# A change to a kernel

A Trainium2 kernel in raw Bass. Each change is traced through the code before it is run; then its result is given, and at the end why.

## The inputs

The reference program's inputs, by name, type and shape:

~~~text
x: float32 [16, 256, 256]
ctx_1024: float32 [16, 120, 256]
mask_Bx1xSxS2_ik1: int32 [16, 1, 256, 120]
L0_attn_pos_emb: float32 [2048, 256]
L0_attn_global_memory: float32 [1, 64, 256]
L0_attn_conv_w: float32 [256, 256, 4]
L0_attn_conv_b: float32 [256]
L0_attn_gate_w: float32 [512, 256]
L0_attn_gate_b: float32 [256]
L0_attn_out_w: float32 [256, 256]
L0_attn_out_b: float32 [256]
L0_xattn_Wq: float32 [256, 256]
L0_xattn_Wk: float32 [256, 256]
L0_xattn_Wv: float32 [256, 256]
L0_xattn_Wo: float32 [256, 256]
L0_ffn_router_w: float32 [8, 256]
L0_ffn_w1: float32 [8, 512, 256]
L0_ffn_w2: float32 [8, 256, 512]
L0_ffn_w3: float32 [8, 512, 256]
~~~

## The kernel

This version passes the check below. Parts that the changes do not touch are left out, as marked.

~~~python
from contextlib import ExitStack
import numpy as np
import concourse.bass as bass
from concourse import mybir
F32 = mybir.dt.float32
BF16 = mybir.dt.bfloat16
I32 = mybir.dt.int32
U32 = mybir.dt.uint32
ALU = mybir.AluOpType
ACT = mybir.ActivationFunctionType
AX_X = mybir.AxisListType.X
P = 128
D = 256
DT = D // P
H = 16
HD = D // H
HU = H // DT
NB = 16
S = 256
# ... lines 20 to 23 left out
KX = 120
# ... lines 25 to 33 left out
SCALE = 1.0 / float(np.sqrt(HD))
Q_PARTS = (0, 0, 0, 1, 1, 2)
K_PARTS = (0, 1, 2, 0, 1, 0)
SLOTS = len(Q_PARTS)
KS = SLOTS * HD
class Memory:
    def __init__(self, nc, a, ctx):
        self.nc, self.a, self.ctx = nc, a, ctx
        self.xres = self.sb("xres", [P, TILES, D])
        self.ident = self.sb("ident", [P, P])
        self.neg_ident = self.sb("neg_ident", [P, P], BF16)
        self.eps = self.sb("eps", [P, 4])
        self.scores = [self.ps(f"ps_scores{i}", [P, HU, P]) for i in range(2)]
        self.turn = self.ps("ps_turn", [P, HU, P])
        self.half = [self.turn[:, 4 * g:4 * g + 4, :] for g in range(2)]
        self.out = self.ps("ps_out", [P, 4, P])
        self.misc = self.ps("ps_misc", [P, 512])
    def sb(self, name, shape, dt=F32, ctx=None):
        return (ctx or self.ctx).enter_context(self.nc.sbuf_tensor(name, shape, dt))
    def ps(self, name, shape):
        return self.ctx.enter_context(self.nc.psum_tensor(name, shape, F32))
    def sem(self, name):
        return self.ctx.enter_context(self.nc.semaphore(name))
def build(nc, a):
    with ExitStack() as ctx:
        m = Memory(nc, a, ctx)
        with ExitStack() as c:
            self_attention(m, c)
        m.w1s = m.sb("w1s", [P, E * DT, HID])
        m.w3s = m.sb("w3s", [P, E * DT, HID])
        m.w2s = m.sb("w2s", [P, E * HT, D])
        with ExitStack() as c:
            cross_attention(m, c)
        with ExitStack() as c:
            experts(m, c)
def self_attention(m, ctx):
    nc, a = m.nc, m.a
    sb = lambda n, s, dt=F32: m.sb(n, s, dt, ctx)
    sem = lambda n: m.sem("sa_" + n)
    UPR = 2 * DT * NT
    OPR = UPR // 2
    R = 2
    NP = NB // R
    GK = 3 * G
    pos = sb("pos", [P, NT, D])
    conv_w = sb("conv_w", [P, DT, CK, D])
    conv_b = sb("conv_b", [P, D])
    gate_w = sb("gate_w", [P, 2 * DT, D])
    gate_b = sb("gate_b", [P, DT])
    out_w = sb("out_w", [P, DT, D])
    out_b = sb("out_b", [P, D])
    memory = sb("memory", [P, D])
    w = [sb(f"w{i}", [P, NT, D]) for i in range(4)]
    wT = sb("wT", [P, DT, R, S])
    wp = sb("wp", [P, 3, DT, R, S], BF16)
    rest = sb("rest", [P, DT, S])
    gn = sb("gn", [P, D])
    gT = sb("gT", [P, DT, GK])
    gp = sb("gp", [P, 3, DT, GK], BF16)
    grest = sb("grest", [P, DT, GK])
    qs = [sb(f"qs{i}", [KS, H, R, S], BF16) for i in range(2)]
    ks = [sb(f"ks{i}", [KS, H, R, S], BF16) for i in range(2)]
    gs = [sb(f"gs{i}", [KS, H, GK], BF16) for i in range(2)]
    vl = [sb(f"vl{i}", [P, NT, H, 2 * HD]) for i in range(2)]
    vg = [sb(f"vg{i}", [P, H, 2 * HD]) for i in range(2)]
    stats = [sb(f"stats{i}", [P, NT, 6]) for i in range(2)]
    mv = [sb(f"mv{i}", [P, NT, 2]) for i in range(2)]
    rstd = [sb(f"rstd{i}", [P, NT, 1]) for i in range(2)]
    rec = [sb(f"rec{i}", [P, H, 1]) for i in range(2)]
    att = [[sb(f"att{n}{kind}", [P, D]) for kind in range(2)] for n in range(NT)]
    attT = sb("attT", [P, 2 * DT, S])
    tanhT = sb("tanhT", [P, DT, S])
    diffT = sb("diffT", [P, DT, S])
    mixT = sb("mixT", [P, DT, S])
    probs = [sb(f"sa_probs{i}", [P, HU, P]) for i in range(2)]
    rowmax = [sb(f"sa_rowmax{i}", [P, HU], BF16) for i in range(2)]
    outT = [sb(f"sa_outT{i}", [P, 4, P]) for i in range(2)]
    w_scr = [nc.dram_tensor(f"w_scr{i}", [3, D, R * S], BF16, kind="Internal").ap() for i in range(2)]
    g_scr = [nc.dram_tensor(f"g_scr{i}", [3, D, GK], BF16, kind="Internal").ap() for i in range(2)]
    x_first, first_in, const_in = sem("x_first"), sem("first_in"), sem("const_in")
    x_in = [sem("x_in0"), sem("x_in1")]
    pool_set, dve_set, bias_set = sem("pool_set"), sem("dve_set"), sem("bias_set")
# ... lines 116 to 127 stand in the diff
        sem(n) for n in ("back_made", "rec_done", "back_read", "att_made", "att_read"))
    gate_made, diff_done, tanh_done, half_done, mixed, proj_made, proj_read = (
        sem(n) for n in ("gate_made", "diff_done", "tanh_done", "half_done", "mixed", "proj_made", "proj_read"))
    N_FIRST, N_CONST = 2 * 16, 9 * 16
    side = [m.half[i].rearrange("p a b -> p (a b)") for i in range(2)]
    def unit(s):
        return s // 4, s // 2 % 2, s % 2
    def sync_program(sp):
        x_t = a["x"].rearrange("b (n p) d -> p (b n) d", p=P)
        def load_x(p):
            t = R * NT * p
# ... lines 139 to 176 stand in the diff
        sp.dma_start(m.xres[:, NT:2 * NT, :], x_t[:, NT:2 * NT, :]).then_inc(x_in[0], 16)
        load_x(1)
        stack_first_pair(0, row0_stored, row0_stacked)
        stack_first_pair(1, w_stored, w_stacked)
        stack_g(0)
        for p in range(1, NP):
            if p < NP - 1:
                load_x(p + 1)
            stack_w(p)
            stack_g(p)
    def gpsimd_program(pool):
        def deviations(c):
            i = c % 2
            pool.wait_ge(mv_done, NT * c + NT)
            if c > 1:
                pool.wait_ge(norm_done, NT * (c - 1))
            pool.tensor_scalar(rstd[i][:], mv[i][:, :, 1:2], EPS, None, ALU.add).then_inc(rstd_done, 1)
            pool.wait_ge(rstd_done, 2 * c + 1)
            pool.tensor_tensor(rstd[i][:], rstd[i][:], m.eps[:, 0:1].unsqueeze(1).broadcast_to((P, NT, 1)),
                               ALU.pow).then_inc(rstd_done, 1)
        def add_pos(c):
            pool.wait_ge(norm_done, NT * c + NT)
            pool.tensor_tensor(w[c % 4][:], w[c % 4][:], pos[:], ALU.add).then_inc(w_done, 1)
        def add_out_bias(c):
            x = m.xres[:, NT * c:NT * c + NT, :]
            pool.wait_ge(norm_done, NT * c + NT)
            pool.tensor_tensor(x, x, out_b[:].unsqueeze(1).broadcast_to((P, NT, D)), ALU.add).then_inc(xb_done, 1)
        def split_w(c):
            r = c % R
            pool.wait_ge(w_first, c + 1)
            if c > 0:
                pool.wait_ge(w_split, 3 * c)
            pool.tensor_tensor(rest[:], wT[:, :, r, :], wp[:, 0, :, r, :], ALU.subtract).then_inc(w_split, 1)
            pool.wait_ge(w_split, 3 * c + 1)
            pool.tensor_copy(wp[:, 1, :, r, :], rest[:]).then_inc(w_split, 1)
            pool.wait_ge(w_split, 3 * c + 2)
            pool.tensor_tensor(wp[:, 2, :, r, :], rest[:], wp[:, 1, :, r, :], ALU.subtract).then_inc(w_split, 1)
        def values_of(c):
            i, g = c % 2, slice(0, G) if c % R == 0 else slice(G, P)
            pool.wait_ge(w_done, c + 1)
            if c > 1:
                pool.wait_ge(valued, UPR * (c - 1))
            pool.tensor_copy(vl[i][:, :, :, 0:HD], w[c % 4][:].rearrange("p n (h d) -> p n h d", d=HD))\
                .then_inc(vl_done, 1)
            pool.wait_ge(conv_read, c // R + 1)
            pool.wait_ge(vl_done, c + 1)
            pool.tensor_copy(vg[i][g, :, 0:HD], gn[g, :].rearrange("p (h d) -> p h d", d=HD)).then_inc(vg_done, 1)
            pool.wait_ge(vg_done, c + 1)
        def split_g(p):
            pool.wait_ge(g_first, p + 1)
            pool.tensor_tensor(grest[:], gT[:], gp[:, 0, :, :], ALU.subtract).then_inc(g_split, 1)
            pool.wait_ge(g_split, 3 * p + 1)
            pool.tensor_copy(gp[:, 1, :, :], grest[:]).then_inc(g_split, 1)
            pool.wait_ge(g_split, 3 * p + 2)
            pool.tensor_tensor(gp[:, 2, :, :], grest[:], gp[:, 1, :, :], ALU.subtract).then_inc(g_split, 1)
        def difference(b):
            pool.wait_ge(att_read, NT * b + NT)
            if b > 0:
                pool.wait_ge(half_done, b)
            pool.tensor_tensor(diffT[:], attT[:, 0:DT, :], attT[:, DT:2 * DT, :], ALU.subtract).then_inc(diff_done, 1)
        pool.memset(m.eps[:, 0:1], -0.5).then_inc(pool_set, 1)
        pool.wait_ge(pool_set, 1)
        deviations(0)
        for i in range(2):
            pool.memset(vl[i][:], 1.0).then_inc(pool_set, 1)
            pool.memset(vg[i][:], 1.0).then_inc(pool_set, 1)
        pool.wait_ge(first_in, N_FIRST)
        pool.wait_ge(pool_set, 5)
        add_pos(0)
        deviations(1)
        add_pos(1)
        split_w(0)
        pool.wait_ge(const_in, N_CONST)
        pool.tensor_scalar(gate_b[:], gate_b[:], 0.5, None, ALU.mult).then_inc(bias_set, 1)
        split_w(1)
        pool.wait_ge(w_split, 6)
        pool.tensor_copy(vg[0][G:P, :, 0:HD], memory[G:P, :].rearrange("p (h d) -> p h d", d=HD)).then_inc(pool_set, 1)
        pool.wait_ge(pool_set, 6)
        pool.tensor_copy(vg[1][0:G, :, 0:HD], memory[0:G, :].rearrange("p (h d) -> p h d", d=HD)).then_inc(pool_set, 1)
        pool.wait_ge(pool_set, 7)
        split_g(0)
        values_of(0)
        deviations(2)
        add_pos(2)
        for c in range(3):
            add_out_bias(c)
        for b in range(NB + 1):
            ahead, nxt, even = b + 3 < NB, b // R + 1 < NP, b % R == 0
            if ahead:
                deviations(b + 3)
                add_pos(b + 3)
            if b + 1 < NB:
                values_of(b + 1)
            if nxt and even:
                split_w(b + 2)
            elif nxt:
                split_g(b // R + 1)
            if b > 0:
                difference(b - 1)
            if nxt and even:
                split_w(b + 3)
            if ahead:
                add_out_bias(b + 3)
    def tensor_program(pe):
        def turn_w(c, bank):
            pe.wait_ge(w_done, c + 1)
            for k in range(DT):
                for n in range(NT):
                    mm = pe.transpose(bank[:, k * S + n * P:k * S + (n + 1) * P], w[c % 4][:, n, k * P:(k + 1) * P],
                                      m.ident[:])
            mm.then_inc(wT_made, 1)
        def compress(p):
            taps = [(k, t) for k in range(DT) for t in range(CK)]
            pe.wait_ge(wT_read, R * p + R)
            for n, (k, t) in enumerate(taps):
                mm = pe.matmul(m.misc[:, 0:D], wT[:, k, :, :].rearrange("p r (g t) -> p t (r g)", t=CK)[:, t, :],
                               conv_w[:, k, t, :], start=(n == 0), stop=(n == len(taps) - 1))
            mm.then_inc(conv_made, 1)
        def turn_g(p):
            pe.wait_ge(conv_read, p + 1)
            for k in range(DT):
                mm = pe.transpose(m.misc[:, k * P:(k + 1) * P], gn[:, k * P:(k + 1) * P], m.ident[:])
            mm.then_inc(gT_made, 1)
        def scores(b, s):
            n, kind, f = unit(s)
            p, r, U = b // R, b % R, UPR * b + s
            i = p % 2
            ps = m.scores[s % 2]
            keys = (lambda h: gs[i][:, f * HU + h, r * G:r * G + P]) if kind else \
# ... lines 306 to 316 stand in the diff
                mm = pe.matmul(ps[:, h, :], keys(h), queries(h), start=(h % 4 == 0), stop=False,
                               skip_group_check=True)
            if kind:
                pe.wait_ge(maxed, U)
                for h in range(HU):
                    mm = pe.matmul(m.turn[:, h, :], queries(h), keys(h), start=(h % 4 == 0), stop=(h % 4 == 3),
                                   skip_group_check=True)
            mm.then_inc(scored, 1)
        def subtract_max(b, s):
            pe.wait_ge(maxed, UPR * b + s + 1)
            for h in range(HU):
                mm = pe.matmul(m.scores[s % 2][:, h, :], rowmax[s % 2][:, h:h + 1].broadcast_to((P, P)),
                               m.neg_ident[:], start=False, stop=(h % 4 == 3), skip_group_check=True)
            mm.then_inc(shifted, 1)
        def values(b, s):
            n, kind, f = unit(s)
            i, U = b % 2, UPR * b + s
            if s == 0:
                pe.wait_ge(vl_done, b + 1)
                pe.wait_ge(vg_done, b + 1)
            if f == 0 and U > 0:
                pe.wait_ge(out_copied, U // 2)
            pe.wait_ge(exped, U + 1)
            for h in range(HU):
                v = vg[i][:, f * HU + h, :] if kind else vl[i][:, n, f * HU + h, :]
                j = h % 4
                mm = pe.matmul(m.out[32 * j:32 * j + 32, 2 * f + h // 4, :], v, probs[s % 2][:, h, :], start=True,
                               stop=True, tile_position=(0, 32 * j), skip_group_check=True)
            mm.then_inc(valued, 1)
        def turn_back(b, n, kind, bank):
            o = OPR * b + 2 * n + kind
            pe.wait_ge(out_copied, o + 1)
            for g in range(4):
                mm = pe.transpose(bank[:, g * P:(g + 1) * P], outT[kind][:, g, :], m.ident[:])
            mm.then_inc(back_made, 1)
        def turn_att(b, n, bank):
            pe.wait_ge(back_read, OPR * b + 2 * n + 2)
            for kind in range(2):
                for k in range(DT):
                    c = (kind * DT + k) * P
                    mm = pe.transpose(bank[:, c:c + P], att[n][kind][:, k * P:(k + 1) * P], m.ident[:])
            mm.then_inc(att_made, 1)
        def gate(b):
            pe.wait_ge(att_read, NT * b + NT)
            for o in range(DT):
                for c in range(2 * DT):
                    mm = pe.matmul(m.misc[:, o * S:(o + 1) * S], gate_w[:, c, o * P:(o + 1) * P], attT[:, c, :],
                                   start=(c == 0), stop=(c == 2 * DT - 1))
            mm.then_inc(gate_made, 1)
        def project(b):
            pe.wait_ge(mixed, b + 1)
            for n in range(NT):
                for k in range(DT):
                    mm = pe.matmul(m.misc[:, n * D:(n + 1) * D], mixT[:, k, n * P:(n + 1) * P], out_w[:, k, :],
                                   start=(k == 0), stop=(k == DT - 1))
            mm.then_inc(proj_made, 1)
        pe.wait_ge(first_in, N_FIRST)
        turn_w(0, m.misc)
        turn_w(1, side[1])
        pe.wait_ge(const_in, N_CONST)
        for k in range(DT):
            mm = pe.transpose(side[0][:, k * G:(k + 1) * G], memory[0:G, k * P:(k + 1) * P], m.ident[0:G, 0:G])
        mm.then_inc(mem_made, 1)
        compress(0)
        turn_g(0)
        pe.wait_ge(dve_set, 1)
        scores(0, 0)
        for b in range(NB + 1):
            p = b // R
            some, more, old, even, nxt = b < NB, b < NB - 1, b > 0, b % R == 0, b // R + 1 < NP
            if some:
                subtract_max(b, 0)
                scores(b, 1)
            if old:
                turn_back(b - 1, 1, 0, side[1])
                values(b - 1, UPR - 1)
            if some:
                subtract_max(b, 1)
                if old:
                    pe.wait_ge(att_read, NT * (b - 1) + 1)
# ... lines 397 to 474 left out
    def scalar_program(act):
# ... lines 476 to 481 left out
        def first_w(c):
            p = c // R
            act.wait_ge(wT_read, c + 1)
            if p > 0:
                act.wait_ge(w_stored, 16 * p)
            if p == 1:
                act.wait_ge(row0_stored, 16)
            act.copy(wp[:, 0, :, c % R, :], wT[:, :, c % R, :]).then_inc(w_first, 1)
        def copy_gT(p):
            act.wait_ge(gT_made, p + 1)
            if p > 0:
                act.wait_ge(g_split, 3 * p)
# ... lines 494 to 496 left out
            if p > 0:
                act.wait_ge(g_stored, 16 * p)
            act.copy(gp[:, 0, :, :], gT[:]).then_inc(g_first, 1)
# ... lines 500 to 580 left out
    def vector_program(dve):
# ... lines 582 to 614 left out
        def divide(b, n, kind, bank):
# ... lines 616 to 620 left out
            dve.reciprocal(rec[kind][:], sums[:, :, HD:HD + 1]).then_inc(rec_done, 1)
# ... lines 622 to 624 left out
            dve.tensor_tensor(att[n][kind][:].rearrange("p (h d) -> p h d", d=HD), sums[:, :, 0:HD],
                              rec[kind][:].broadcast_to((P, H, HD)), ALU.mult).then_inc(back_read, 1)
# ... lines 627 to 648 left out
        add_conv_bias(0)
        apply_norm(2)
        maxima(0, 0)
        for b in range(NB + 1):
            some, more, old, even = b < NB, b < NB - 1, b > 0, b % R == 0
            ahead, nxt = b + 3 < NB, b // R + 1 < NP
            if some:
                maxima(b, 1)
            if old:
                divide(b - 1, 1, 0, side[1])
            if ahead:
                normalise(b + 3)
            if some:
                maxima(b, 2)
            if ahead:
                apply_norm(b + 3)
            if some:
                maxima(b, 3)
            if old:
                divide(b - 1, 1, 1, m.misc[:])
            if some:
                maxima(b, 4)
            if some:
                maxima(b, 5)
                divide(b, 0, 0, side[0])
            if some:
                maxima(b, 6)
            if old:
                mix_row(b - 1)
            if nxt and even:
                add_conv_bias(b // R + 1)
            if some:
                maxima(b, 7)
                divide(b, 0, 1, m.misc[:])
            if more:
                maxima(b + 1, 0)
            if old:
                residual(b - 1)
    with nc.Block() as block:
        block.sync(sync_program)
        block.gpsimd(gpsimd_program)
        block.tensor(tensor_program)
        block.scalar(scalar_program)
        block.vector(vector_program)
def cross_attention(m, ctx):
    nc, a = m.nc, m.a
    sb = lambda n, s, dt=F32: m.sb(n, s, dt, ctx)
    sem = lambda n: m.sem("xa_" + n)
    UPR = DT * NT
    wq, wk, wv, wo = (sb(n + "_sb", [P, DT, D]) for n in ("WqT", "WkT", "WvT", "WoT"))
    masked_score = sb("masked_score", [P, 1])
    xn = sb("xn", [P, NT, D])
    nT = sb("nT", [P, DT, S])
    ctx_n = [sb(f"ctx_n{i}", [KX, D]) for i in range(2)]
    cT = [sb(f"cT{i}", [P, DT, KX]) for i in range(2)]
    qT = sb("qT", [P, DT, S])
    qp = sb("qp", [P, 3, DT, S], BF16)
    kT = sb("kT", [P, DT, KX])
    kp = sb("kp", [P, 3, DT, KX], BF16)
    rest = sb("xrest", [P, DT, S])
    qs = [sb(f"xqs{i}", [KS, H, S], BF16) for i in range(2)]
    ks = [sb(f"xks{i}", [KS, H, KX], BF16) for i in range(2)]
    vx = [sb(f"vx{i}", [KX, H, 2 * HD]) for i in range(2)]
    mask = [sb(f"mask{i}", [P, NT, KX], I32) for i in range(2)]
    zero = [sb(f"zero{i}", [P, NT, KX], I32) for i in range(2)]
    stats = sb("xstats", [P, NT, 6])
    mv = sb("xmv", [P, NT, 2])
    rstd = sb("xrstd", [P, NT, 1])
    rec = sb("xrec", [P, H, 1])
    att = sb("xatt", [P, D])
    attT = sb("xattT", [P, DT, P])
    probs = [sb(f"xa_probs{i}", [P, HU, P]) for i in range(2)]
    probsT = [sb(f"xa_probsT{i}", [P, HU, P]) for i in range(2)]
    rowmax = [sb(f"xa_rowmax{i}", [P, HU], BF16) for i in range(2)]
    outT = [sb(f"xa_outT{i}", [P, 4, P]) for i in range(2)]
    q_scr = [nc.dram_tensor(f"q_scr{i}", [3, D, S], BF16, kind="Internal").ap() for i in range(2)]
    k_scr = [nc.dram_tensor(f"k_scr{i}", [3, D, KX], BF16, kind="Internal").ap() for i in range(2)]
    const_in, pool_set, row_in = sem("const_in"), sem("pool_set"), sem("row_in")
    stats_done, mv_done, rstd_done, norm_done, zero_done = (
        sem(n) for n in ("stats_done", "mv_done", "rstd_done", "norm_done", "zero_done"))
# ... lines 729 to 736 stand in the diff
    back_made, rec_done, back_read, att_made, att_read, proj_made, proj_read = (
        sem(n) for n in ("back_made", "rec_done", "back_read", "att_made", "att_read", "proj_made", "proj_read"))
    N_CONST = 4 * 16
    def sync_program(sp):
        ctx_t = a["ctx"].rearrange("b k d -> k b d")
        mask_t = a["mask"].rearrange("b (n p) k -> p (b n) k", p=P)
        w1_t = a["w1T"].rearrange("e (k p) h -> p (e k) h", p=P)
        w3_t = a["w3T"].rearrange("e (k p) h -> p (e k) h", p=P)
        w2_t = a["w2T"].rearrange("e (k p) d -> p (e k) d", p=P)
        def load(b):
            i = b % 2
            if b > 0:
                sp.wait_ge(row_in, 80 * b)
            if b > 1:
                sp.wait_ge(cT_made, b - 1)
                sp.wait_ge(zero_done, b - 1)
            sp.dma_start(ctx_n[i][:].unsqueeze(1), ctx_t[:, b:b + 1, :]).then_inc(row_in, 16)
            sp.dma_start(mask[i][:], mask_t[:, NT * b:NT * b + NT, :]).then_inc(row_in, 16)
# ... lines 755 to 778 stand in the diff
        load(1)
        stack_row(0)
        load(2)
        stack_row(1)
        for b in range(NB - 2):
            if b < NB - 3:
                load(b + 3)
            stack_row(b + 2)
    def gpsimd_program(pool):
        def deviations(b):
            pool.wait_ge(mv_done, NT * b + NT)
            if b > 0:
                pool.wait_ge(norm_done, NT * b)
            pool.tensor_scalar(rstd[:], mv[:, :, 1:2], EPS, None, ALU.add).then_inc(rstd_done, 1)
            pool.wait_ge(rstd_done, 2 * b + 1)
            pool.tensor_tensor(rstd[:], rstd[:], m.eps[:, 0:1].unsqueeze(1).broadcast_to((P, NT, 1)),
                               ALU.pow).then_inc(rstd_done, 1)
        def make_zero(b):
            pool.wait_ge(row_in, 80 * b + 80)
            if b > 1:
                pool.wait_ge(masked, UPR * (b - 1))
            pool.tensor_scalar(zero[b % 2][:], mask[b % 2][:], 0.0, None, ALU.is_equal).then_inc(zero_done, 1)
        def split_row(b):
            pool.wait_ge(q_first, b + 1)
            if b > 0:
                pool.wait_ge(k_split, 3 * b)
            pool.tensor_tensor(rest[:], qT[:], qp[:, 0, :, :], ALU.subtract).then_inc(q_split, 1)
            pool.wait_ge(q_split, 3 * b + 1)
            pool.tensor_copy(qp[:, 1, :, :], rest[:]).then_inc(q_split, 1)
            pool.wait_ge(q_split, 3 * b + 2)
            pool.tensor_tensor(qp[:, 2, :, :], rest[:], qp[:, 1, :, :], ALU.subtract).then_inc(q_split, 1)
            pool.wait_ge(k_first, b + 1)
            pool.wait_ge(q_split, 3 * b + 3)
            pool.tensor_tensor(rest[:, :, 0:KX], kT[:], kp[:, 0, :, :], ALU.subtract).then_inc(k_split, 1)
            pool.wait_ge(k_split, 3 * b + 1)
            pool.tensor_copy(kp[:, 1, :, :], rest[:, :, 0:KX]).then_inc(k_split, 1)
            pool.wait_ge(k_split, 3 * b + 2)
            pool.tensor_tensor(kp[:, 2, :, :], rest[:, :, 0:KX], kp[:, 1, :, :], ALU.subtract).then_inc(k_split, 1)
        pool.memset(masked_score[:], 1e-9 / SCALE).then_inc(pool_set, 1)
        for i in range(2):
            pool.memset(vx[i][:], 1.0).then_inc(pool_set, 1)
        pool.wait_ge(pool_set, 3)
        deviations(0)
        deviations(1)
        split_row(0)
        make_zero(0)
        deviations(2)
        split_row(1)
        make_zero(1)
        for b in range(NB - 2):
            if b < NB - 3:
                deviations(b + 3)
            split_row(b + 2)
            make_zero(b + 2)
    def tensor_program(pe):
        def features(weights, xT, n):
            for o in range(DT):
                for k in range(DT):
                    mm = pe.matmul(m.misc[:, o * n:(o + 1) * n], weights[:, k, o * P:(o + 1) * P], xT[:, k, :],
                                   start=(k == 0), stop=(k == DT - 1))
            return mm
        def turn_n(b):
            pe.wait_ge(norm_done, NT * b + NT)
            for k in range(DT):
                for n in range(NT):
                    mm = pe.transpose(m.misc[:, k * S + n * P:k * S + (n + 1) * P], xn[:, n, k * P:(k + 1) * P],
                                      m.ident[:])
            mm.then_inc(nT_made, 1)
        def turn_c(b):
            pe.wait_ge(row_in, 80 * b + 80)
            for k in range(DT):
                mm = pe.transpose(m.misc[:, k * KX:(k + 1) * KX], ctx_n[b % 2][:, k * P:(k + 1) * P],
                                  m.ident[0:KX, 0:KX])
            mm.then_inc(cT_made, 1)
        def queries(b):
            pe.wait_ge(nT_read, b + 1)
            features(wq, nT, S).then_inc(q_made, 1)
        def keys(b):
            pe.wait_ge(cT_read, b + 1)
            features(wk, cT[b % 2], KX).then_inc(k_made, 1)
        def make_values(b):
            pe.wait_ge(cT_read, b + 1)
            for k in range(DT):
                mm = pe.matmul(m.misc[0:KX, 0:D], cT[b % 2][:, k, :], wv[:, k, :], start=(k == 0),
                               stop=(k == DT - 1))
            mm.then_inc(v_made, 1)
        def scores(b, s):
# ... lines 866 to 872 stand in the diff
                mm = pe.matmul(m.scores[s % 2][:, h, 0:KX], qs[i][:, f * HU + h, n * P:(n + 1) * P],
                               ks[i][:, f * HU + h, :], start=(h % 4 == 0), stop=False, skip_group_check=True)
            mm.then_inc(scored, 1)
        def subtract_max(b, s):
            pe.wait_ge(maxed, UPR * b + s + 1)
            for g in range(2):
                mm = pe.matmul(m.scores[s % 2][:, 4 * g:4 * g + 4, 0:KX], m.neg_ident[:],
                               rowmax[s % 2][:, 4 * g:4 * g + 4].unsqueeze(2).broadcast_to((P, 4, KX)),
                               start=False, stop=True, skip_group_check=True)
            mm.then_inc(shifted, 1)
        def turn(b, s):
            U = UPR * b + s
            pe.wait_ge(exped, U + 1)
            for g in range(2):
                if U > 0:
                    pe.wait_ge(half_read[g], U)
                for h in range(4):
                    mm = pe.transpose(m.half[g][0:KX, h, :], probs[s % 2][:, 4 * g + h, 0:KX], m.ident[:])
                mm.then_inc(turned, 1)
        def values(b, s):
            f, U = s % DT, UPR * b + s
            if s == 0:
                pe.wait_ge(v_read, b + 1)
            pe.wait_ge(half_read[0], U + 1)
            pe.wait_ge(half_read[1], U + 1)
            if f == 0 and U > 0:
                pe.wait_ge(out_copied, U // 2)
            for h in range(HU):
                j = h % 4
                mm = pe.matmul(m.out[32 * j:32 * j + 32, 2 * f + h // 4, :], vx[b % 2][:, f * HU + h, :],
                               probsT[s % 2][0:KX, h, :], start=True, stop=True, tile_position=(0, 32 * j),
                               skip_group_check=True)
            mm.then_inc(valued, 1)
        def turn_back(b, n):
            pe.wait_ge(out_copied, NT * b + n + 1)
            for g in range(4):
                mm = pe.transpose(m.misc[:, g * P:(g + 1) * P], outT[n][:, g, :], m.ident[:])
            mm.then_inc(back_made, 1)
        def turn_att(b, n):
            pe.wait_ge(back_read, NT * b + n + 1)
            for k in range(DT):
                mm = pe.transpose(m.misc[:, k * P:(k + 1) * P], att[:, k * P:(k + 1) * P], m.ident[:])
            mm.then_inc(att_made, 1)
        def project(b, n):
            pe.wait_ge(att_read, NT * b + n + 1)
            for k in range(DT):
                mm = pe.matmul(m.misc[:, 0:D], attT[:, k, :], wo[:, k, :], start=(k == 0), stop=(k == DT - 1))
            mm.then_inc(proj_made, 1)
        pe.wait_ge(const_in, N_CONST)
        pe.wait_ge(pool_set, 3)
        turn_n(0)
        pe.wait_ge(nT_read, 1)
        turn_c(0)
        pe.wait_ge(cT_read, 1)
        queries(0)
        pe.wait_ge(q_read, 1)
        keys(0)
        pe.wait_ge(k_read, 1)
        make_values(0)
        pe.wait_ge(v_read, 1)
        turn_n(1)
        pe.wait_ge(nT_read, 2)
        turn_c(1)
        pe.wait_ge(cT_read, 2)
        queries(1)
        pe.wait_ge(q_read, 2)
        keys(1)
        scores(0, 0)
        for b in range(NB + 1):
            some, more, ahead, old = b < NB, b < NB - 1, b < NB - 2, b > 0
            if some:
                scores(b, 1)
            if old:
                if b > 1:
                    pe.wait_ge(proj_read, NT * (b - 1))
                else:
                    pe.wait_ge(v_read, 2)
                turn_back(b - 1, 0)
            if some:
                subtract_max(b, 0)
# ... lines 953 to 1022 left out
    def scalar_program(act):
# ... lines 1024 to 1029 left out
        def copy_q(b):
            act.wait_ge(q_made, b + 1)
            if b > 0:
                act.wait_ge(q_split, 3 * b)
            act.copy(qT[:], m.misc[:].rearrange("p (k t) -> p k t", k=DT)).then_inc(q_read, 1)
        def first_q(b):
            act.wait_ge(q_read, b + 1)
            if b > 0:
                act.wait_ge(q_stored, 16 * b)
            act.copy(qp[:, 0, :, :], qT[:]).then_inc(q_first, 1)
        def copy_k(b):
            act.wait_ge(k_made, b + 1)
            if b > 0:
                act.wait_ge(k_split, 3 * b)
            act.copy(kT[:], m.misc[:, 0:DT * KX].rearrange("p (k t) -> p k t", k=DT)).then_inc(k_read, 1)
            act.wait_ge(k_read, b + 1)
            if b > 0:
                act.wait_ge(k_stored, 16 * b)
            act.copy(kp[:, 0, :, :], kT[:]).then_inc(k_first, 1)
        def copy_v(b):
# ... lines 1050 to 1052 left out
            act.copy(vx[b % 2][:, :, 0:HD], m.misc[0:KX, 0:D].rearrange("p (h d) -> p h d", d=HD))\
# ... lines 1054 to 1123 left out
    def vector_program(dve):
# ... lines 1125 to 1153 left out
        def divide(b, n):
# ... lines 1155 to 1157 left out
            dve.reciprocal(rec[:], sums[:, :, HD:HD + 1]).then_inc(rec_done, 1)
# ... lines 1159 to 1161 left out
            dve.tensor_tensor(att[:].rearrange("p (h d) -> p h d", d=HD), sums[:, :, 0:HD],
                              rec[:].broadcast_to((P, H, HD)), ALU.mult).then_inc(back_read, 1)
# ... lines 1164 to 1210 left out
def experts(m, ctx):
# ... lines 1212 to 1221 left out
    out_stored = m.sem("out_stored")
# ... lines 1223 to 1229 left out
def route(m, ctx, xn_dram, sum_dram, slot_row, slot_share, tile_expert):
    nc, a = m.nc, m.a
    sb = lambda n, s, dt=F32: m.sb(n, s, dt, ctx)
    sem = lambda n: m.sem("rt_" + n)
# ... lines 1234 to 1236 left out
    before = sb("before_sb", [P, P])
# ... lines 1238 to 1268 left out
    const_in, pool_set = sem("const_in"), sem("pool_set")
    stats_done, mv_done, rstd_done, norm_done = (
        sem(n) for n in ("stats_done", "mv_done", "rstd_done", "norm_done"))
    stored = [sem("stored0"), sem("stored1")]
    sums_stored = sem("sums_stored")
    nT_made, nT_read, logits_made = sem("nT_made"), sem("nT_read"), sem("logits_made")
    shifted, exped, stepped, selected, counted = (
        sem(n) for n in ("shifted", "exped", "stepped", "selected", "counted"))
    hot_done, shares_done, placed = sem("hot_done"), sem("shares_done"), sem("placed")
# ... lines 1278 to 1289 left out
    def sync_program(sp):
# ... lines 1291 to 1294 left out
        sp.dma_start(before[:], a["before"]).then_inc(const_in, 16)
# ... lines 1296 to 1332 left out
    def tensor_program(pe):
# ... lines 1334 to 1356 left out
        pe.matmul(prefix_ps, before[:], flat(sel), start=True, stop=True)
# ... lines 1358 to 1488 left out
def expert_tiles(m, ctx, xn_dram, sum_dram, slot_row, slot_share, tile_expert):
    nc = m.nc
    sb = lambda n, s, dt=F32: m.sb(n, s, dt, ctx)
    sem = lambda n: m.sem("et_" + n)
# ... lines 1493 to 1504 left out
    from_done, x_in, x_turned, xT_read, h_made, silu_done, gate_done = (
        sem(n) for n in ("from_done", "x_in", "x_turned", "xT_read", "h_made", "silu_done", "gate_done"))
    gate_turned, gT_read, y_made, y_scaled, to_done, share_done, y_added = (
        sem(n) for n in ("gate_turned", "gT_read", "y_made", "y_scaled", "to_done", "share_done", "y_added"))
# ... lines 1509 to 1634 left out
def layout(x, ctx_1024, mask_Bx1xSxS2_ik1, L0_attn_pos_emb, L0_attn_global_memory, L0_attn_conv_w,
# ... lines 1636 to 1639 left out
    return {
# ... lines 1641 to 1650 left out
        "ident": np.eye(P, dtype=np.float32), "before": np.triu(np.ones((P, P), np.float32), 1),
# ... lines 1652 to 1665 left out
~~~

## The check

Each version is built for the chip and then run in the instruction-level simulator with its race detector on. The run must end, and the outputs must be finite and agree with the reference within bounds. A version can fail by a data race, a semaphore race, a deadlock, NaN or inf, wrong values, a read of memory that it has not written, or a refusal by the build. The simulator fills memory that was never written with NaN and refuses most reads of bytes that still belong to an earlier tile.

## Change 1, to the kernel above

~~~diff
--- before.py
+++ after.py
@@ -116,12 +116,13 @@
     stats_done, mv_done, rstd_done, norm_done, w_done = (
         sem(n) for n in ("stats_done", "mv_done", "rstd_done", "norm_done", "w_done"))
     wT_made, wT_read, w_first, w_split = (sem(n) for n in ("wT_made", "wT_read", "w_first", "w_split"))
-    row0_stored, row0_stacked, w_stored, w_stacked = (
-        sem(n) for n in ("row0_stored", "row0_stacked", "w_stored", "w_stacked"))
+    row0_stored, w_stored = sem("row0_stored"), sem("w_stored")
+    row0_stacked, w_stacked, g_stacked = (
+        [sem(f"{n}{i}") for i in range(3)] for n in ("row0_stacked", "w_stacked", "g_stacked"))
     vl_done, xb_done, vg_done = sem("vl_done"), sem("xb_done"), sem("vg_done")
     mem_made, mem_read, conv_made, conv_read, gT_made, gT_read = (
         sem(n) for n in ("mem_made", "mem_read", "conv_made", "conv_read", "gT_made", "gT_read"))
-    g_first, g_split, g_stored, g_stacked = (sem(n) for n in ("g_first", "g_split", "g_stored", "g_stacked"))
+    g_first, g_split, g_stored = (sem(n) for n in ("g_first", "g_split", "g_stored"))
     scored, maxed, shifted, exped, valued, out_copied = (
         sem(n) for n in ("scored", "maxed", "shifted", "exped", "valued", "out_copied"))
     back_made, rec_done, back_read, att_made, att_read = (
@@ -139,38 +140,42 @@
             if p > 1:
                 sp.wait_ge(x_in[p % 2], 16 * (p // 2))
             sp.dma_start(m.xres[:, t:t + R * NT, :], x_t[:, t:t + R * NT, :]).then_inc(x_in[p % 2], 16)
-        def stack(dst, scratch, parts, loaded):
+        def stack(dst, scratch, parts, loaded, before, under_way):
             for s, part in enumerate(parts):
-                sp.dma_start(dst[s * HD:(s + 1) * HD], scratch[part].rearrange("(h d) t -> d h t", d=HD))\
-                    .then_inc(loaded, 16)
+                if s > 2 or under_way:
+                    sp.wait_ge(loaded[s % 3], before + 16 * (s // 3))
+                sp.dma_start(dst[s:KS:SLOTS], scratch[part].rearrange("(h d) t -> d h t", d=HD))\
+                    .then_inc(loaded[s % 3], 16)
         def stack_first_pair(r, stored, stacked):
             rows = w_scr[0][:, :, r * S:(r + 1) * S]
             sp.wait_ge(w_split, 3 * r + 3)
             sp.dma_start(rows.rearrange("c (k p) t -> p c k t", p=P), wp[:, :, :, r, :]).then_inc(stored, 16)
             sp.wait_ge(stored, 16)
-            stack(qs[0][:, :, r, :], rows, Q_PARTS, stacked)
-            stack(ks[0][:, :, r, :], rows, K_PARTS, stacked)
+            stack(qs[0][:, :, r, :], rows, Q_PARTS, stacked, 0, False)
+            stack(ks[0][:, :, r, :], rows, K_PARTS, stacked, 32, True)
         def stack_w(p):
             i = p % 2
             sp.wait_ge(w_split, 3 * R * (p + 1))
-            sp.wait_ge(w_stacked, 192 * p)
+            for loaded in w_stacked:
+                sp.wait_ge(loaded, 64 * p)
             sp.dma_start(w_scr[i].rearrange("c (k p) t -> p c k t", p=P), wp[:].rearrange("p c k r t -> p c k (r t)"))\
                 .then_inc(w_stored, 16)
             sp.wait_ge(w_stored, 16 * p + 16)
             if p > 1:
                 sp.wait_ge(scored, R * UPR * (p - 1))
-            stack(qs[i][:].rearrange("k h r t -> k h (r t)"), w_scr[i], Q_PARTS, w_stacked)
-            stack(ks[i][:].rearrange("k h r t -> k h (r t)"), w_scr[i], K_PARTS, w_stacked)
+            stack(qs[i][:].rearrange("k h r t -> k h (r t)"), w_scr[i], Q_PARTS, w_stacked, 64 * p, False)
+            stack(ks[i][:].rearrange("k h r t -> k h (r t)"), w_scr[i], K_PARTS, w_stacked, 64 * p + 32, True)
         def stack_g(p):
             i = p % 2
             sp.wait_ge(g_split, 3 * p + 3)
             if p > 0:
-                sp.wait_ge(g_stacked, 96 * p)
+                for loaded in g_stacked:
+                    sp.wait_ge(loaded, 32 * p)
             sp.dma_start(g_scr[i].rearrange("c (k p) t -> p c k t", p=P), gp[:]).then_inc(g_stored, 16)
             sp.wait_ge(g_stored, 16 * p + 16)
             if p > 1:
                 sp.wait_ge(scored, R * UPR * (p - 1))
-            stack(gs[i][:], g_scr[i], K_PARTS, g_stacked)
+            stack(gs[i][:], g_scr[i], K_PARTS, g_stacked, 32 * p, False)
         sp.dma_start(m.xres[:, 0:NT, :], x_t[:, 0:NT, :]).then_inc(x_first, 16)
         sp.dma_start(m.ident[:], a["ident"]).then_inc(first_in, 16)
         sp.dma_start(pos[:], a["pos_emb"][0:S].rearrange("(n p) d -> p n d", p=P)).then_inc(first_in, 16)
@@ -306,11 +311,14 @@
                 (lambda h: ks[i][:, f * HU + h, r, n * P:(n + 1) * P])
             queries = lambda h: qs[i][:, f * HU + h, r, n * P:(n + 1) * P]
             if s == 0 and b == 0:
-                pe.wait_ge(row0_stacked, 192)
+                for loaded in row0_stacked:
+                    pe.wait_ge(loaded, 64)
             elif s == 0:
-                pe.wait_ge(w_stacked, 192 * p + 192)
+                for loaded in w_stacked:
+                    pe.wait_ge(loaded, 64 * p + 64)
             if s == 2:
-                pe.wait_ge(g_stacked, 96 * p + 96)
+                for loaded in g_stacked:
+                    pe.wait_ge(loaded, 32 * p + 32)
             if U > 1:
                 pe.wait_ge(exped, U - 1)
             for h in range(HU):
@@ -729,8 +737,9 @@
     nT_made, nT_read, cT_made, cT_read, q_made, q_read, k_made, k_read, v_made, v_read = (
         sem(n) for n in ("nT_made", "nT_read", "cT_made", "cT_read", "q_made", "q_read", "k_made", "k_read",
                          "v_made", "v_read"))
-    q_first, q_split, q_stored, k_first, k_split, k_stored, stacked = (
-        sem(n) for n in ("q_first", "q_split", "q_stored", "k_first", "k_split", "k_stored", "stacked"))
+    q_first, q_split, q_stored, k_first, k_split, k_stored = (
+        sem(n) for n in ("q_first", "q_split", "q_stored", "k_first", "k_split", "k_stored"))
+    stacked = [sem(f"stacked{i}") for i in range(3)]
     scored, masked, maxed, shifted, exped, turned, valued, out_copied = (
         sem(n) for n in ("scored", "masked", "maxed", "shifted", "exped", "turned", "valued", "out_copied"))
     half_read = [sem("half0_read"), sem("half1_read")]
@@ -755,24 +764,27 @@
             sp.dma_start(m.w1s[:, b:b + 1, :], w1_t[:, b:b + 1, :]).then_inc(row_in, 16)
             sp.dma_start(m.w3s[:, b:b + 1, :], w3_t[:, b:b + 1, :]).then_inc(row_in, 16)
             sp.dma_start(m.w2s[:, 2 * b:2 * b + 2, :], w2_t[:, 2 * b:2 * b + 2, :]).then_inc(row_in, 16)
-        def stack(dst, scratch, parts):
+        def stack(dst, scratch, parts, before, under_way):
             for s, part in enumerate(parts):
-                sp.dma_start(dst[s * HD:(s + 1) * HD, :, :],
-                             scratch[part].rearrange("(h d) t -> d h t", d=HD)).then_inc(stacked, 16)
+                if s > 2 or under_way:
+                    sp.wait_ge(stacked[s % 3], before + 16 * (s // 3))
+                sp.dma_start(dst[s:KS:SLOTS], scratch[part].rearrange("(h d) t -> d h t", d=HD))\
+                    .then_inc(stacked[s % 3], 16)
         def stack_row(b):
             i = b % 2
             sp.wait_ge(q_split, 3 * b + 3)
             if b > 0:
-                sp.wait_ge(stacked, 192 * b)
+                for loaded in stacked:
+                    sp.wait_ge(loaded, 64 * b)
             sp.dma_start(q_scr[i].rearrange("c (k p) t -> p c k t", p=P), qp[:]).then_inc(q_stored, 16)
             sp.wait_ge(k_split, 3 * b + 3)
             sp.dma_start(k_scr[i].rearrange("c (k p) t -> p c k t", p=P), kp[:]).then_inc(k_stored, 16)
             if b > 1:
                 sp.wait_ge(scored, UPR * (b - 1))
             sp.wait_ge(q_stored, 16 * b + 16)
-            stack(qs[i], q_scr[i], Q_PARTS)
+            stack(qs[i], q_scr[i], Q_PARTS, 64 * b, False)
             sp.wait_ge(k_stored, 16 * b + 16)
-            stack(ks[i], k_scr[i], K_PARTS)
+            stack(ks[i], k_scr[i], K_PARTS, 64 * b + 32, True)
         for w, name in ((wq, "WqT"), (wk, "WkT"), (wv, "WvT"), (wo, "WoT")):
             sp.dma_start(w[:], a[name].rearrange("(k p) o -> p k o", p=P)).then_inc(const_in, 16)
         load(0)
@@ -866,7 +878,8 @@
             n, f = s // DT, s % DT
             i, U = b % 2, UPR * b + s
             if s == 0:
-                pe.wait_ge(stacked, 192 * b + 192)
+                for loaded in stacked:
+                    pe.wait_ge(loaded, 64 * b + 64)
             if U > 1:
                 pe.wait_ge(exped, U - 1)
             for h in range(HU):
~~~

### Trace

1. The hunks, in order.
 - Self-attention semaphores: `row0_stacked`, `w_stacked` and `g_stacked` become lists of three. `row0_stored`, `w_stored` and `g_stored` stay single.
 - Self-attention `stack`: takes `before, under_way`, adds waits, rotates increments over `loaded[s % 3]`, and writes `dst[s:KS:SLOTS]` instead of `dst[s * HD:(s + 1) * HD]`.
 - Self-attention `stack_first_pair`, `stack_w`, `stack_g`: pass bases 0/32, 64p/64p+32 and 32p, and the last two wait on every member of their list before storing to scratch again.
 - PE `scores`: waits per member for 64, 64p+64 and 32p+32.
 - Cross-attention: `stacked` becomes three semaphores, and `stack`, `stack_row` and `scores` follow the same scheme.

2. Names. The generator yields three lists from `sem(f"{n}{i}")`, and it unpacks into three names. These become `sa_row0_stacked0` to `sa_g_stacked2`, and `xa_stacked0` to `xa_stacked2`, all distinct. Printed semaphores come to 52 then 58 in self-attention and 42 then 44 in cross-attention. Routing and the expert tiles show about 34, and `out_stored` adds one. About 137 is well below the 256 per NeuronCore.

3. Which partitions are written? KS = 6*16 = 96 and SLOTS = 6. For s=0, `dst[0:96:6]` is 0, 6, ..., 90, which is 16 partitions. For s=3 it is 3, 9, ..., 93; for s=5 it is 5, 11, ..., 95. The source `"(h d) t -> d h t"` has 16 rows of d, so the shapes agree. The six sets are disjoint and their union is 0..95, so no row of `qs`, `ks` or `gs` stays unwritten, and none is out of bounds.

4. Does the new row order alter the dot product? Slot s, feature d now sits at row 6d+s in `qs`, in `ks` and in `gs`, since all go through the same `stack`. `pe.matmul(ps[:, h, :], keys(h), queries(h), ...)` contracts row against row, so row 6d+s still pairs Q_PARTS[s] with K_PARTS[s] at the same d. Both operands still start at partition 0 and span 96. Only the order of an fp32 sum changes. The same holds for the turned matmul into `m.turn` and for cross-attention, where both `qs[i]` and `ks[i]` pass through one `stack`.

5. Is a partition step of 6 a legal operand? The one-row rule for dim 0 concerns compute engines; these are DMAs from `sp`. The Trainium skill's page on DMA says that the DGE takes the partition from dim 0 only, and faults later dims that step partitions. Here the step of 6 is in dim 0, and later dims (h, then t or the merged `(r t)`) stay inside the partition row. For `qs[0][:, :, r, :]` the inner dims are h with step R*S and t with step 1. Dim 0 has count 16 on both sides, as before, and the contiguous runs have the same length. The destination is SBUF bf16 at even addresses. The cross-attention handle is indexed by a single slice, a shape of indexing that `qs[i][:]` already uses on 4-D handles.

6. Can an intermediate wait be met by the wrong DMA? The same page warns that two DMAs in flight on one semaphore can make up a count together. Take `stack_w(1)`, before = 64, all three members waited to 64. s=0,1,2 issue with no wait, one per member. s=3 waits `loaded[0]` >= 64+16 = 80, reached only when s=0 has fully landed, then issues. s=4 and s=5 wait `loaded[1]` and `loaded[2]` >= 80. The `ks` call has before = 96, under way: s=0 waits `loaded[0]` >= 96, which needs s=3 of Q complete; s=1 and s=2 do likewise. s=3,4,5 wait for 112. The end value is 64+64 = 128 per member. Never are two DMAs on one member outstanding.

7. First trips. `stack_first_pair(0, ...)`: `row0_stacked[i]` starts at 0; Q issues at 0, waits 16; K waits 32, then 48; it ends at 64. `scores(0, 0)` waits 64 on each. `stack_first_pair(1, ...)` does the same on `w_stacked`, ending at 64. `scores(1, 0)` has p = 0 and waits 64*0+64 = 64. These match.

8. Middle and last trips. `stack_w(4)` waits 256, ends at 320, and b=8 waits 64*4+64 = 320. `stack_w(7)` waits 448, ends at 512, and b=14 waits 512. At b=15, p is 7 again and the wait is already met. For g, p=0 issues from 0, waits 16 and ends at 32; `scores` at s=2 waits 32. p=7 waits 224, ends at 256, and PE waits 256. At the `stack_g` entry for p>0 each member is waited to 32p, so its first three unwaited DMAs find nothing outstanding.

9. Cross-attention. b=0: Q from 0, waits 16, K waits 32 then 48, ends 64; `scores(0,0)` waits 64. b=1: entry waits 64, ends at 128. b=15: entry 960, end 1024, and PE waits 64*15+64 = 1024. The `k_stored` wait still precedes the first read of `k_scr`, and `q_stored` precedes that of `q_scr`.

10. Could buffer reuse have lost an ordering? `stack_w` rewrites `w_scr[i]` only after all members reach 64p. Every DMA to a member is ordered before the value waited for, so the three waits cover the twelve reads that one wait for 192p covered. The write to `qs[i]` still follows `scored` >= R*UPR*(p-1): for p=2, 16. `row0_stacked` has no reader on SP after the first pair except the new internal waits. Its tail reads of `w_scr[0]` must precede the store in `stack_w(2)`. That store waits `w_split` >= 18, made by `split_w(5)` in the Pool loop at b=2, after `values_of(3)`, which waits `valued` >= 16. Those values follow `scores(0, 0)`, which now waits on all three row0 members. The chain stands.

11. Do the interleaved destinations race? Of one `stack` call at most three DMAs are in flight together, on partitions congruent to different s mod 6. The bytes are disjoint; a detector that compared only bounding ranges would object, but nothing printed shows it to be so coarse.

12. Can the new waits hang? Each SP wait is for a DMA already issued earlier on SP, which depends on no further engine. Between `stack` DMAs SP issues nothing another engine must have for those to land. Loads behind them are only later, as `load_x(p + 1)` still precedes `stack_w(p)`. No cycle forms.

13. Weighing. Counts, shapes and pairing agree on every trip, and no fault is found. The riskiest new access is the strided `dst[s:KS:SLOTS]`, closed by its step lying in dim 0 and by the sets mod 6 being disjoint. The rotated semaphores are closed by `sp.wait_ge(loaded[s % 3], before + 16 * (s // 3))`. The remaining doubt is how the build and the detector treat a stepped partition slice. The forecast is a pass.

Verdict before the run: it passes the check (chance of passing: 85 in 100).

### Result

The version passed the check. It also gave the right result on a Trainium2 chip.

## Why change 1 passed

A near version failed with a semaphore race:

~~~text
SemaphoreRace: SP (I-64) waits for semaphore $118 sa_row0_stacked >= 16, which can be met by SP (I-60) (incremented it to 16) and also by SP (I-62) (incremented it to 48): on hardware the wait may pass after either.
~~~

From that version to this one (the hunks that bear on the fault; 5 others are left out):

~~~diff
--- before.py
+++ after.py
@@ -117,10 +117,11 @@
         sem(n) for n in ("stats_done", "mv_done", "rstd_done", "norm_done", "w_done"))
     wT_made, wT_read, w_first, w_split = (sem(n) for n in ("wT_made", "wT_read", "w_first", "w_split"))
-    row0_stored, row0_stacked, w_stored, w_stacked = (
-        sem(n) for n in ("row0_stored", "row0_stacked", "w_stored", "w_stacked"))
+    row0_stored, w_stored = sem("row0_stored"), sem("w_stored")
+    row0_stacked, w_stacked, g_stacked = (
+        [sem(f"{n}{i}") for i in range(3)] for n in ("row0_stacked", "w_stacked", "g_stacked"))
     vl_done, xb_done, vg_done = sem("vl_done"), sem("xb_done"), sem("vg_done")
     mem_made, mem_read, conv_made, conv_read, gT_made, gT_read = (
         sem(n) for n in ("mem_made", "mem_read", "conv_made", "conv_read", "gT_made", "gT_read"))
-    g_first, g_split, g_stored, g_stacked = (sem(n) for n in ("g_first", "g_split", "g_stored", "g_stacked"))
+    g_first, g_split, g_stored = (sem(n) for n in ("g_first", "g_split", "g_stored"))
     scored, maxed, shifted, exped, valued, out_copied = (
         sem(n) for n in ("scored", "maxed", "shifted", "exped", "valued", "out_copied"))
@@ -140,9 +141,10 @@
                 sp.wait_ge(x_in[p % 2], 16 * (p // 2))
             sp.dma_start(m.xres[:, t:t + R * NT, :], x_t[:, t:t + R * NT, :]).then_inc(x_in[p % 2], 16)
-        def stack(dst, scratch, parts, loaded, before):
+        def stack(dst, scratch, parts, loaded, before, under_way):
             for s, part in enumerate(parts):
-                if s > 2:
-                    sp.wait_ge(loaded, before + 16 * (s - 2))
-                sp.dma_start(dst[s:KS:SLOTS], scratch[part].rearrange("(h d) t -> d h t", d=HD)).then_inc(loaded, 16)
+                if s > 2 or under_way:
+                    sp.wait_ge(loaded[s % 3], before + 16 * (s // 3))
+                sp.dma_start(dst[s:KS:SLOTS], scratch[part].rearrange("(h d) t -> d h t", d=HD))\
+                    .then_inc(loaded[s % 3], 16)
         def stack_first_pair(r, stored, stacked):
             rows = w_scr[0][:, :, r * S:(r + 1) * S]
@@ -150,10 +152,11 @@
             sp.dma_start(rows.rearrange("c (k p) t -> p c k t", p=P), wp[:, :, :, r, :]).then_inc(stored, 16)
             sp.wait_ge(stored, 16)
-            stack(qs[0][:, :, r, :], rows, Q_PARTS, stacked, 0)
-            stack(ks[0][:, :, r, :], rows, K_PARTS, stacked, 96)
+            stack(qs[0][:, :, r, :], rows, Q_PARTS, stacked, 0, False)
+            stack(ks[0][:, :, r, :], rows, K_PARTS, stacked, 32, True)
         def stack_w(p):
             i = p % 2
             sp.wait_ge(w_split, 3 * R * (p + 1))
-            sp.wait_ge(w_stacked, 192 * p)
+            for loaded in w_stacked:
+                sp.wait_ge(loaded, 64 * p)
             sp.dma_start(w_scr[i].rearrange("c (k p) t -> p c k t", p=P), wp[:].rearrange("p c k r t -> p c k (r t)"))\
                 .then_inc(w_stored, 16)
@@ -308,9 +312,12 @@
             queries = lambda h: qs[i][:, f * HU + h, r, n * P:(n + 1) * P]
             if s == 0 and b == 0:
-                pe.wait_ge(row0_stacked, 192)
+                for loaded in row0_stacked:
+                    pe.wait_ge(loaded, 64)
             elif s == 0:
-                pe.wait_ge(w_stacked, 192 * p + 192)
+                for loaded in w_stacked:
+                    pe.wait_ge(loaded, 64 * p + 64)
             if s == 2:
-                pe.wait_ge(g_stacked, 96 * p + 96)
+                for loaded in g_stacked:
+                    pe.wait_ge(loaded, 32 * p + 32)
             if U > 1:
                 pe.wait_ge(exped, U - 1)
~~~

The likeliest break was a count inside `stack`, where `sp` waits part-way through a series of DMAs. In the near version all twelve stack DMAs of row 0 incremented one `row0_stacked`. Three went out with no wait, then s=3 waited for `before + 16 * (s - 2)`, which is 16. The message says this wait can be met by I-60 (to 16) and also by I-62 (to 48), so it does not say which DMA landed.

The rule is in the message, and the Trainium skill's DMA page gives the hardware ground: each DMA's increments arrive from engines that finish independently, so DMAs in flight on one semaphore can fill a count together.

Here `.then_inc(loaded[s % 3], 16)` gives neighbouring DMAs different semaphores, and `sp.wait_ge(loaded[s % 3], before + 16 * (s // 3))` lets a member be reused only after its previous DMA. For row 0, member 0 runs: Q s=0 to 16, wait 16, Q s=3 to 32; the K call passes 32 and True, so wait 32, K s=0 to 48, wait 48, K s=3 to 64. PE waits for 64 on all three.

The original kernel also had one semaphore, but no wait inside `stack`; its PE wait of 192 equals all twelve increments, so only the full set meets it.

The trace in hindsight. The forecast was right. Step 6 decided it: each member has at most one DMA outstanding, and 80, 96 and 112 recount correctly. Steps 7 to 9 hold too, with 64, 320, 512 and 1024.

The result settles the doubt over the strided slice for build, detector and chip.

To carry over. When waits are put between DMAs that share a completion semaphore, check at each wait that every increment the wait does not count is ordered after the wait, or after the increments it counts.
